# A change to a kernel

A Trainium2 kernel in raw Bass. Each change is traced through the code before it is run; then its result is given, and at the end why.

## The inputs

From the reference program:

~~~python
kernel_name = 'mk_recurrent_d4_jaxref_r8_e2b9bb'
~~~

The reference program's inputs, by name, type and shape:

~~~text
L0_attn_x: float32 [8, 256, 128]
L0_attn_qk_w: float32 [128, 256]
L0_attn_qk_b: float32 [256]
L0_attn_lepe_w: float32 [3, 128, 128]
L0_attn_lepe_b: float32 [128]
L0_ffn_in_proj_w: float32 [384, 128]
L0_ffn_in_proj_b: float32 [384]
L0_ffn_out_w: float32 [128, 128]
L0_ffn_out_b: float32 [128]
L0_ffn_ln1_g: float32 [128]
L0_ffn_ln1_b: float32 [128]
L0_ffn_router_w: float32 [8, 128]
L0_ffn_router_b: float32 [8]
L0_ffn_w1: float32 [8, 128, 128]
L0_ffn_b1: float32 [8, 128]
L0_ffn_w2: float32 [8, 128, 128]
L0_ffn_b2: float32 [8, 128]
L0_ffn_ln2_g: float32 [128]
L0_ffn_ln2_b: float32 [128]
L1_attn_ln_scale: float32 [128]
L1_attn_ln_bias: float32 [128]
L1_attn_W_hidden: float32 [128, 512]
L1_attn_b_hidden: float32 [512]
L1_attn_W_qk: float32 [128, 128]
L1_attn_b_qk: float32 [128]
L1_attn_os_weight: float32 [2, 128]
L1_attn_os_bias: float32 [2, 128]
L1_attn_W_out: float32 [256, 128]
L1_attn_b_out: float32 [128]
L1_ffn_Wr: float32 [128, 8]
L1_ffn_br: float32 [8]
L1_ffn_W1: float32 [8, 128, 512]
L1_ffn_b1: float32 [8, 512]
L1_ffn_W2: float32 [8, 512, 128]
L1_ffn_b2: float32 [8, 128]
L1_ffn_gamma: float32 [128]
L1_ffn_beta: float32 [128]
L1_ffn_token_mask: int32 [4, 256]
L2_attn_Wq: float32 [128, 128]
L2_attn_bq: float32 [128]
L2_attn_Wk: float32 [128, 128]
L2_attn_bk: float32 [128]
L2_attn_Wv: float32 [128, 128]
L2_attn_bv: float32 [128]
L2_ffn_wf: float32 [128, 128]
L2_ffn_uf: float32 [128, 128]
L2_ffn_bf: float32 [128]
L2_ffn_wi: float32 [128, 128]
L2_ffn_ui: float32 [128, 128]
L2_ffn_bi: float32 [128]
L2_ffn_wc: float32 [128, 128]
L2_ffn_uc: float32 [128, 128]
L2_ffn_bc: float32 [128]
L2_ffn_wo: float32 [128, 128]
L2_ffn_uo: float32 [128, 128]
L2_ffn_bo: float32 [128]
L2_ffn_in_c: float32 [128]
L3_attn_Wr: float32 [128, 2]
L3_attn_br: float32 [2]
L3_attn_step_bias: float32 [3]
L3_attn_ln1_g: float32 [128]
L3_attn_ln1_b: float32 [128]
L3_attn_ln2_g: float32 [128]
L3_attn_ln2_b: float32 [128]
L3_attn_ls1: float32 [128]
L3_attn_ls2: float32 [128]
L3_attn_Wqkv: float32 [128, 384]
L3_attn_Wout: float32 [128, 128]
L3_attn_Wgate: float32 [128, 128]
L3_attn_Win_ssm: float32 [128, 256]
L3_attn_conv_w: float32 [128, 1, 4]
L3_attn_conv_b: float32 [128]
L3_attn_Wout_ssm: float32 [128, 128]
L3_attn_Wg: float32 [128, 8]
L3_attn_W1: float32 [8, 128, 256]
L3_attn_W2: float32 [8, 256, 128]
L3_attn_W3: float32 [8, 128, 256]
L3_ffn_norm_scale: float32 [128]
L3_ffn_gate_w: float32 [128, 8]
L3_ffn_gate_b: float32 [8]
L3_ffn_mlp1_w: float32 [8, 128, 512]
L3_ffn_mlp1_b: float32 [8, 512]
L3_ffn_mlp2_w: float32 [8, 256, 128]
L3_ffn_mlp2_b: float32 [8, 128]
~~~

## The kernel

This version passes the check below. Parts that the changes do not touch are left out, as marked.

~~~python
import numpy as np
import concourse.bass as bass
from concourse import mybir
from concourse.alu_op_type import AluOpType as ALU
F32 = mybir.dt.float32
BF16 = mybir.dt.bfloat16
I32 = mybir.dt.int32
ACT = mybir.ActivationFunctionType
AX = mybir.AxisListType.X
P = 128
C = 128
NB, NS = 8, 256
NT = NB * NS // P
TOK = NB * NS
E = 8
EPS = 1e-5
# ... lines 17 to 20 left out
class Mark:
    def __init__(self, total, sem, step):
        self.total, self.sem, self.step = total, sem, step
        self.base = total[0]
    def up(self):
        self.total[0] += 1
        return self.sem, self.step
    def at(self, k):
        return self.sem, (self.base + k + 1) * self.step
    def now(self):
        return self.sem, self.total[0] * self.step
# ... lines 32 to 39 left out
def later(lane, idle):
    for _ in range(idle):
# ... lines 42 to 53 left out
        self.at, n = {}, 0
# ... lines 55 to 114 left out
class Net:
    def __init__(self, nc, ins, out):
        self.nc, self.ins, self.out, self.signals, self.same = nc, ins, out, {}, {}
        for same in (SAME_PE, SAME_DVE, SAME_ACT, SAME_LOAD, SAME_POOL):
            for layer in same:
                for first, name in zip(max(same, key=lambda s: len(s.split())).split(), layer.split()):
                    self.same[name] = first
        sb = self.sbuf
        self.x = sb("x", [P, NT, C])
        self.xn = sb("xn", [P, NT, C])
        self.xT = sb("xT", [P, NB, NS + 2])
        self.s = sb("s", [P, NT, C])
        self.g = sb("g", [P, NT, C])
        self.t1_ids = sb("t1", [P, NT, C + 1])
        self.t1 = self.t1_ids[:, :, 0:C]
        self.tT = sb("tT", [P, TOK])
        self.work = sb("work", [P, 10496])
        self.c = Pack(CONSTS).on(sb("consts", [P, Pack(CONSTS).width]))
        w0, r0, w1, r1, w2, r2, w3, r3 = (Pack(f) for f in (W0, R0, W1, R1, W2, R2, W3, R3))
        wts = sb("weights", [P, max(w0.width + r0.width + w1.width + r1.width, w3.width + r3.width + TOK + NT)])
        self.w0, self.r0 = w0.on(wts, 0), r0.on(wts, w0.width)
        a = w0.width + r0.width
        self.w1, self.r1 = w1.on(wts, a), r1.on(wts, a + w1.width)
        self.w3, self.r3 = w3.on(wts, 0), r3.on(wts, w3.width)
        w2s = sb("weights2", [P, w2.width + r2.width])
        self.w2, self.r2 = w2.on(w2s, 0), r2.on(w2s, w2.width)
        a = w3.width + r3.width
        self.beyond = wts[:, a:a + TOK + NT]
        self.stats = sb("stats", [P, NT, 6])
        self.v = [sb(f"small{i}", [P, NT]) for i in range(15)]
        self.k8 = [sb(f"byexpert{i}", [P, NT, E]) for i in range(8)]
        self.e8 = [sb(f"experts{i}", [P, E]) for i in range(4)]
        self.routes = [(sb(f"idx{n}", [P, 4, NT], I32), sb(f"gates{n}", [P, 2, NT]), sb(f"expert_of{n}", [1, TILES], I32))
                       for n in range(2)]
        self.scrap = sb("scrap", [P, 1])
# ... lines 150 to 156 stand in the diff
        self.zero = sb("zero", [P, C + 1])
        self.bf16_ones = sb("bf16_ones", [P, 128])[:, :]
        self.expert_number = sb("expert_number", [1, TILES], I32)
        self.keep = sb("keep", [P, NT])
        self.back_to = sb("back_to", [P, 2 * TILES], I32)
        self.norm_factor = sb("norm_factor", [P, 4, NT])
        self.banks = nc.alloc_psum_tensor("banks", [P, 8 * 512], F32)
        dt = nc.dram_tensor
        tiles = (24, 1, 40, 40)
        self.xs = [dt(f"xs{n}", (t * P, C + (n != 1)), F32, kind="Internal").ap() for n, t in enumerate(tiles)]
        self.ys = [dt(f"ys{n}", (t * P, C), F32, kind="Internal").ap() for n, t in enumerate((16, 32, 32, 32))]
        self.rows = dt("rows", (TOK, C), F32, kind="Internal").ap()
        self.parts = [dt(f"{n}_parts", (3 * 8, NB, 16 * NS), BF16, kind="Internal").ap() for n in "qk"]
        self.D, self.A, self.G = self.sig("dve_step"), self.sig("act_step"), self.sig("pool_step")
    def sbuf(self, name, shape, dt=F32):
        return self.nc.alloc_sbuf_tensor(name, shape, dt)
    def sig(self, name, step=1):
        name = self.same.get(name, name)
        if name not in self.signals:
            self.signals[name] = ([0], self.nc.alloc_semaphore(f'{len(self.signals)}_{name}'))
        return Mark(*self.signals[name], step)
    def bank(self, i, n=512):
        return self.banks[:, i * 512:i * 512 + n]
    def xT_tile(self, t):
        return self.xT[:, t // 2, 1 + 128 * (t % 2):129 + 128 * (t % 2)]
    def run(self, *stages):
        weave(*[s.pe() for s in stages])
        weave(*[s.dve() for s in stages])
        weave(*[s.act() for s in stages])
        weave(*[s.pool() for s in stages])
        weave(*[s.sp() for s in stages])
class Stage:
    def __init__(self, n):
        self.n, self.c, nc = n, n.c, n.nc
        self.tensor, self.vector, self.scalar, self.gpsimd, self.sync = nc.tensor, nc.vector, nc.scalar, nc.gpsimd, nc.sync
        self.D, self.A, self.G = n.D, n.A, n.G
# ... lines 193 to 213 left out
        return later(self.stage.act(), self.idle)
    def pool(self):
        return self.stage.pool()
    def sp(self):
        return later(self.stage.sp(), self.idle)
class Start(Stage):
    def setup(self):
        n = self.n
        n.x_in = [n.sig(f"x_in{q}", 16) for q in range(4)]
        n.c_in, n.zeroed, n.edge = n.sig("consts_in", 16), n.sig("zeroed"), n.sig("edge")
        n.w_in = {w: n.sig(f"{w}_in", 16) for w in ("w0", "r0", "w1", "r1", "w2", "r2", "w3", "r3")}
        n.cleared = [n.sig(f"cleared{i}", 16) for i in range(4)]
    def load(self, name, pack, rows=False):
        dst, src = pack.tensor[:, pack.start:pack.start + pack.width], self.n.ins[name]
        self.sync.dma_start(dst, src.broadcast_to((P, pack.width)) if rows else src).then_inc(*self.n.w_in[name].up())
    def sp(self):
        n, sp = self.n, self.sync
        x = n.ins["x"].rearrange("(t p) c -> p t c", p=P)
        for q in range(4):
            sp.dma_start(n.x[:, 4 * q:4 * q + 4, :], x[:, 4 * q:4 * q + 4, :]).then_inc(*n.x_in[q].up())
        sp.dma_start(self.c.tensor[:, :], n.ins["consts"]).then_inc(*n.c_in.up())
        self.load("w0", n.w0)
        self.load("r0", n.r0, True)
        sp.wait_ge(*n.zeroed.at(0))
        for i, tiles in enumerate((24, 32, 40, 40)):
            sp.dma_start((n.ys if i == 1 else n.xs)[i].rearrange("(t p) c -> p t c", p=P),
                         grow(n.zero[:, 0:C + (i != 1)], tiles)).then_inc(*n.cleared[i].up())
        self.load("w1", n.w1)
        self.load("r1", n.r1, True)
        self.load("w2", n.w2)
        self.load("r2", n.r2, True)
# ... lines 245 to 254 stand in the diff
    def setup(self):
        pass
    def sp(self):
        n, sp = self.n, self.sync
        sp.wait_ge(*n.gate_made.at(3))
        self.load("w3", n.w3)
        self.load("r3", n.r3, True)
# ... lines 262 to 279 stand in the diff
        self.src, self.dst, self.source, self.gain, self.bias, self.free = src, dst, source, gain, bias, free
        super().__init__(n)
# ... lines 282 to 287 stand in the diff
            return self.gained_d.at(0) if t < 11 else self.gained_p.at(0)
        return self.rows_a.at(t // 3) if t % 3 == 2 else self.rows_d.at(t - t // 3)
    def tile(self, t):
        for s in self.source(t):
            self.vector.wait_ge(*s)
    def dve(self):
        n, v, D, st = self.n, self.vector, self.D, self.n.stats
        diff, both, q, var, rstd, nmr = (n.v[i][:, :] for i in range(6))
        for t in self.tiles:
            self.tile(t)
            v.bn_stats(st[:, t, :], self.src[:, t, :]).then_inc(*D.up())
            yield
        v.wait_ge(*D.now())
        v.tensor_tensor(diff, st[:, :, 1], st[:, :, 4], ALU.subtract).then_inc(*D.up())
        v.tensor_tensor(both, st[:, :, 1], st[:, :, 4], ALU.add)
        v.tensor_tensor(q, st[:, :, 2], st[:, :, 5], ALU.add)
        v.wait_ge(*D.now())
        v.tensor_tensor(diff, diff, diff, ALU.mult).then_inc(*D.up())
# ... lines 306 to 313 stand in the diff
        for s in self.free:
            v.wait_ge(*s)
        v.wait_ge(*self.factors.at(0))
        for t in range(NT):
            if t % 3 != 2:
                v.tensor_scalar(self.dst[:, t, :], self.src[:, t, :], rstd[:, t:t + 1], nmr[:, t:t + 1], ALU.mult,
                                ALU.add).then_inc(*self.rows_d.up())
                yield
        if self.gain is not None:
            d = self.dst[:, 0:11, :]
            v.wait_ge(*self.rows_d.at(10))
            v.wait_ge(*self.rows_a.at(4))
            v.tensor_tensor(d, d, grow(self.gain, 11), ALU.mult).then_inc(*D.up())
            v.wait_ge(*D.now())
            v.tensor_tensor(d, d, grow(self.bias, 11), ALU.add).then_inc(*self.gained_d.up())
        yield
# ... lines 330 to 335 stand in the diff
        for t in range(2, NT, 3):
            a.activation(self.dst[:, t, :], self.src[:, t, :], ACT.Identity, bias=nmr[:, t:t + 1],
                         scale=rstd[:, t:t + 1]).then_inc(*self.rows_a.up())
            yield
    def pool(self):
        if self.gain is not None:
            g, G, d = self.gpsimd, self.G, self.dst[:, 11:NT, :]
            g.wait_ge(*self.rows_d.at(10))
            g.wait_ge(*self.rows_a.at(4))
            g.tensor_tensor(d, d, grow(self.gain, NT - 11), ALU.mult).then_inc(*G.up())
            g.wait_ge(*G.now())
            g.tensor_tensor(d, d, grow(self.bias, NT - 11), ALU.add).then_inc(*self.gained_p.up())
        yield
class Norms(Stage):
    def __init__(self, n, once, twice, source):
        self.once, self.twice, self.source = once, twice, source
        super().__init__(n)
# ... lines 353 to 358 stand in the diff
        if self.once is not None:
            return self.rows_a.at(t)
        return self.rows_a.at(t // 3) if t % 3 == 2 else self.rows_d.at(t - t // 3)
    def late_done(self, t):
        return self.rows_a.at(NT // 3 + t)
    def factor(self, which, t):
        f = self.n.norm_factor
        return f[:, which, t:t + 1], f[:, 2 + which, t:t + 1]
    def on_dve(self, dst, which, t):
        rstd, nmr = self.factor(which, t)
        self.vector.tensor_scalar(dst[:, t, :], self.n.x[:, t, :], rstd, nmr, ALU.mult, ALU.add).then_inc(*self.rows_d.up())
    def on_act(self, dst, which, t):
        rstd, nmr = self.factor(which, t)
        self.scalar.activation(dst[:, t, :], self.n.x[:, t, :], ACT.Identity, bias=nmr, scale=rstd).then_inc(*self.rows_a.up())
    def late(self, t):
        self.on_act(self.n.xn, 0, t)
# ... lines 375 to 382 stand in the diff
            v.bn_stats(st[:, t, :], n.x[:, t, :]).then_inc(*D.up())
        yield
        v.wait_ge(*D.now())
        v.tensor_tensor(diff, st[:, :, 1], st[:, :, 4], ALU.subtract).then_inc(*D.up())
        v.tensor_tensor(both, st[:, :, 1], st[:, :, 4], ALU.add)
        v.tensor_tensor(q, st[:, :, 2], st[:, :, 5], ALU.add)
        v.wait_ge(*D.now())
        v.tensor_tensor(diff, diff, diff, ALU.mult).then_inc(*D.up())
        v.wait_ge(*D.now())
        v.tensor_scalar(q, q, 1.0 / C, EPS, ALU.mult, ALU.add).then_inc(*D.up())
# ... lines 393 to 400 stand in the diff
        yield
        v.wait_ge(*self.factors.at(0))
        for t in range(NT):
            if self.once is not None:
                self.on_dve(self.once, 0, t)
            elif t % 3 != 2:
# ... lines 407 to 412 stand in the diff
                self.on_act(self.twice, 1, t)
        yield
class Turn(Stage):
    def __init__(self, n, src, dst, source, gain=None, bias=None, free=(), banks=(0, 1, 2, 3), pe_free=(), by_dve=(0, 2)):
        self.src, self.dst, self.source, self.gain, self.bias = src, dst, source, gain, bias
        self.by_dve = () if gain is not None else by_dve
        self.free, self.use_banks, self.pe_free = free, banks, pe_free
        super().__init__(n)
    def setup(self):
        n = self.n
        self.turned, self.out_d, self.out_a = n.sig("turned"), n.sig("turned_out_d"), n.sig("turned_out_a")
    def done(self, q):
        if q in self.by_dve:
            return self.out_d.at(self.by_dve.index(q))
        return self.out_a.at([p for p in range(4) if p not in self.by_dve].index(q))
    def pe(self):
        n, pe = self.n, self.tensor
        for s in self.pe_free:
            pe.wait_ge(*s)
        for q in range(4):
            ps = n.bank(self.use_banks[q])
            for p in range(q):
                if self.use_banks[p] == self.use_banks[q]:
                    pe.wait_ge(*self.done(p))
            for r in range(4):
                pe.wait_ge(*self.source(4 * q + r))
                ins = pe.transpose(ps[:, r * 128:(r + 1) * 128], self.src[:, 4 * q + r, :], self.c["ident"])
            ins.then_inc(*self.turned.up())
            yield
    def shaped(self, q):
        d, ps = self.dst(q), self.n.bank(self.use_banks[q])
# ... lines 444 to 489 left out
class Router(Stage):
# ... lines 491 to 507 left out
    def dve_top2(self, lg):
        n, v, D = self.n, self.vector, self.D
        io, u, low, l2 = grow(self.c["iota8"], NT), n.k8[3][:, :, :], n.v[8][:, :], n.k8[4][:, :, :]
        cur = lg
        v.wait_ge(*self.lg.at(0))
        for i in range(2):
            m, oh = n.v[6 + i][:, :], n.k8[1 + i][:, :, :]
# ... lines 515 to 529 left out
    def dve_pair_softmax(self, w1, w2):
        n, v, D, t = self.n, self.vector, self.D, self.n.v[9][:, :]
# ... lines 532 to 537 left out
        v.reciprocal(w1, w1).then_inc(*D.up())
# ... lines 539 to 544 left out
    def pe_prefix(self, k, marks, bank):
        pe, ps = self.tensor, self.n.bank(bank)
        flat = marks[:, :, :].rearrange("p t e -> p (t e)")
        pe.wait_ge(*self.asked.at(k))
        pe.matmul(ps[:, 0:128], self.c["before"], flat, start=True, stop=True)
        pe.matmul(ps[:, 128:256], self.c["ones"], flat, start=True, stop=True).then_inc(*self.summed.up())
    def dve_prefix(self, k, out, bank):
        n, v, D, ps = self.n, self.vector, self.D, self.n.bank(bank)
        tot = n.k8[5][:, :, :].rearrange("p t e -> p (t e)")
        incl = n.k8[7][:, :, :].rearrange("p t e -> p (t e)")
# ... lines 555 to 564 left out
    def dve_place(self, oh, values, out):
        v, D, u = self.vector, self.D, self.n.k8[3][:, :, :]
# ... lines 567 to 570 left out
    def dve_slots(self, ohs, route, bank, pause=0):
        n, v, D = self.n, self.vector, self.D
        idx, gates, expert_of = n.routes[route]
        if len(ohs) == 2:
            v.wait_ge(*D.now())
            v.tensor_tensor(n.k8[4][:, :, :], ohs[0][:, :, :], ohs[1][:, :, :], ALU.add).then_inc(*self.asked.up())
        at = n.k8[6][:, :, :]
        for _ in range(pause):
            yield
        self.dve_prefix(0, at, bank)
        cnt = n.k8[7][:, :, :].rearrange("p t e -> p (t e)").rearrange("p (e t) -> p e t", t=NT)[:, :, NT - 1]
# ... lines 582 to 584 left out
        v.tensor_scalar(n.ei[:, :], n.ei[:, :], 7, 7, ALU.logical_shift_right, ALU.logical_shift_left).then_inc(*D.up())
# ... lines 586 to 603 left out
        v.tensor_scalar(expert_of[:, :], n.tile_n[:, :], float(E - 1), 128.0, ALU.min, ALU.mult).then_inc(*self.tiles.up())
        if self.numbered:
            v.tensor_scalar(n.expert_number[:, :], n.tile_n[:, :], float(E - 1), None, ALU.min).then_inc(*self.tiles.up())
class Dispatch(Stage):
# ... lines 608 to 615 left out
    def pool(self):
# ... lines 617 to 620 left out
        for k in range(NT * self.fan):
# ... lines 622 to 625 left out
            if k == NT and self.ids is not None:
                g.wait_ge(*self.sent.at(NT - 1))
                g.tensor_scalar(self.ids, self.ids, float(TOK), None, ALU.add).then_inc(*self.G.up())
# ... lines 629 to 653 left out
class Ready(Stage):
    def __init__(self, n, function):
        self.function = function
        super().__init__(n)
    def act(self):
        a, n = self.scalar, self.n
        a.wait_ge(*self.A.now())
        a.activation(n.scrap[:, :], n.scrap[:, :], self.function).then_inc(*self.A.up())
        yield
class TurnedGate(Stage):
# ... lines 664 to 666 left out
    def setup(self):
        n = self.n
        self.turned, self.silu, self.back, self.made = (n.sig(f"gate_{s}") for s in ("turned", "silu", "back", "made"))
        n.gate_made = self.made
    def done(self, t):
        return self.made.at(t // 4)
# ... lines 673 to 685 left out
    def act(self):
        n, a = self.n, self.scalar
        for q in range(4):
            a.wait_ge(*self.turned.at(q))
            a.activation(n.tT[:, q * 512:(q + 1) * 512], n.bank(q), ACT.Silu, bias=self.bias, scale=self.gain).then_inc(*self.silu.up())
        yield
    def dve(self):
        n, v, D = self.n, self.vector, self.D
        for q in range(5):
# ... lines 695 to 698 left out
            if q:
                v.wait_ge(D.sem, D.total[0] - (q < 4))
                x = n.x[:, 4 * q - 4:4 * q, :]
                v.tensor_tensor(x, x, n.g[:, 4 * q - 4:4 * q, :], ALU.add).then_inc(*self.made.up())
        yield
class Experts(Stage):
# ... lines 705 to 708 left out
        self.xs, self.ys, self.sources, self.w1, self.w2, self.route, self.before = xs, ys, sources, weights1, weights2, route, before
        super().__init__(n)
    RETURNS, gain, bias = 8, 1.0, 0.0
    def setup(self):
# ... lines 713 to 719 left out
        at = [0]
# ... lines 721 to 723 left out
        self.rows, self.hT, self.hm, self.ha, self.at_ = ([part(w) for _ in range(4)]
                                                          for w in (C + 1, C, self.F, self.F, self.F))
        self.yb = [part(C) for _ in range(self.RETURNS)]
# ... lines 727 to 796 left out
    def act(self):
# ... lines 798 to 813 left out
        if self.A.total[0]:
            a.wait_ge(*self.A.now())
        a.activation(self.n.scrap[:, :], self.n.scrap[:, :], self.BUSY).then_inc(*self.A.up())
# ... lines 817 to 875 left out
class GeluExperts(Experts):
# ... lines 877 to 939 left out
    def act(self):
# ... lines 941 to 952 left out
        a.wait_ge(*self.A.now())
        a.activation(self.n.scrap[:, :], self.n.scrap[:, :], self.BUSY).then_inc(*self.A.up())
# ... lines 955 to 987 left out
class FullExperts(Stage):
# ... lines 989 to 992 left out
    def setup(self):
# ... lines 994 to 998 left out
        w, flat = n.work, [a[:, :, :].rearrange("p t c -> p (t c)") for a in (n.g, n.t1_ids)]
        self.rows = [flat[k // NT][:, k % NT * 128:k % NT * 128 + 128] for k in range(20)]
# ... lines 1001 to 1010 left out
        at = 0
# ... lines 1012 to 1049 left out
    def act(self):
# ... lines 1051 to 1053 left out
        if self.A.total[0]:
            a.wait_ge(*self.A.now())
        a.activation(n.scrap[:, :], n.scrap[:, :], ACT.Gelu).then_inc(*self.A.up())
# ... lines 1057 to 1064 left out
    def dve(self):
# ... lines 1066 to 1076 left out
        for e in range(E + 1):
            turned(e + 1)
            if e:
# ... lines 1080 to 1082 left out
                for r, (k, p, last, _) in enumerate(self.answers(m)):
# ... lines 1084 to 1101 left out
class HeadsAttention(Stage):
    PROJ = (("k", 0), ("k", 1), ("q", 0), ("k", 2), ("k", 3), ("q", 1), ("q", 2), ("q", 3))
    def setup(self):
        n = self.n
        (self.proj, self.v_mm, self.used, self.out_d, self.made_d, self.shifted, self.soft, self.out_a, self.vals, self.exped, self.ctx,
         self.made_p, self.based) = (n.sig(f"mha_{s}") for s in (
             "projected", "v_mm", "used", "q_out", "made", "shifted", "softmax", "k_out", "values", "exp", "context",
# ... lines 1109 to 1121 left out
    def made(self, k):
        before = sum(self.pooled(i) for i in range(k))
# ... lines 1124 to 1135 left out
    def pe(self):
# ... lines 1137 to 1150 left out
        for k in range(32):
            prod = self.prods[k % 6]
            pe.wait_ge(*self.made(k))
# ... lines 1154 to 1170 left out
    def make(self, eng, k, made):
# ... lines 1172 to 1180 left out
        eng.tensor_tensor(*self.product(k)).then_inc(*made.up())
    def dve(self):
        n, v, D = self.n, self.vector, self.D
# ... lines 1184 to 1195 left out
        for g in range(2):
# ... lines 1197 to 1206 left out
            v.reciprocal(self.sm, self.sm).then_inc(*D.up())
# ... lines 1208 to 1211 left out
    def act(self):
# ... lines 1213 to 1223 left out
        for g in range(2):
            a.wait_ge(*self.shifted.at(g))
            a.activation(self.sc[g], self.sc[g], ACT.Exp, scale=float(np.float32(8.0) ** np.float32(-0.5))).then_inc(*self.exped.up())
# ... lines 1227 to 1244 left out
class LinearFeatures(Stage):
# ... lines 1246 to 1248 left out
    def setup(self):
# ... lines 1250 to 1252 left out
        at = [3600]
# ... lines 1254 to 1256 left out
        self.e, self.r, self.uek, self.rotk = ([part(512) for _ in range(2)] for _ in range(4))
# ... lines 1258 to 1321 left out
        n, v, D, c = self.n, self.vector, self.D, self.c
# ... lines 1323 to 1392 left out
class LinearRows(Stage):
# ... lines 1394 to 1418 left out
    def dve(self):
        n, v, D = self.n, self.vector, self.D
        heads = lambda a: a.rearrange("p (r h e) -> p r h e", r=4, e=16)
        rows = lambda a: a.rearrange("p (r c) -> p r c", c=C)
        for _ in range(4):
            yield
        for j in range(4):
# ... lines 1426 to 1428 left out
            v.reciprocal(self.zz, self.zz).then_inc(*D.up())
# ... lines 1430 to 1435 left out
            for _ in range(5):
# ... lines 1437 to 1459 left out
class Route0(Router):
# ... lines 1461 to 1464 left out
    def pe(self):
        n = self.n
        self.pe_logits(lambda t: n.tT[:, t * 128:(t + 1) * 128], n.w0["router"], self.free + [self.turn.done(q) for q in range(4)], 4)
        self.pe_prefix(0, n.k8[1], 5)
        yield
    def dve(self):
        n, v, D = self.n, self.vector, self.D
        lg, io, oh = n.k8[0][:, :, :], grow(self.c["iota8"], NT), n.k8[1][:, :, :]
# ... lines 1473 to 1476 left out
        self.dve_place(n.k8[2][:, :, :], io, i2)
# ... lines 1478 to 1483 left out
        yield from self.dve_slots([n.k8[1]], 0, 5)
# ... lines 1485 to 1489 left out
        n, v, D = self.n, self.vector, self.D
# ... lines 1491 to 1499 left out
class SumNorm(Norm):
    def tile(self, t):
        n, v, D = self.n, self.vector, self.D
        for s in self.source(t):
            v.wait_ge(*s)
        v.tensor_tensor(n.t1[:, t, :], n.t1[:, t, :], n.g[:, t, :], ALU.add).then_inc(*D.up())
        v.wait_ge(*D.now())
def layer0(n):
    n.run(Start(n))
    n.norm0 = Norm(n, n.x, n.xn, lambda t: [n.x_in[t // 4].at(0)])
    n.run(n.norm0)
    n.turn = Turn(n, n.xn, lambda q: n.xT[:, 2 * q:2 * q + 2, 1:1 + NS], n.norm0.done, free=[n.edge.at(0)], pe_free=[n.c_in.at(0)])
    n.run(n.turn)
    heads = HeadsAttention(n)
    n.run(heads)
    out = HeadsOut(n, heads)
    norm = Norm(n, n.t1, n.t1, lambda t: [out.added.at(t)])
    n.run(out, norm)
    conv = LocalConv(n, out)
    n.run(conv)
    n.turn = Turn(n, n.t1, lambda q: n.tT[:, q * 512:(q + 1) * 512], norm.done, n.w0["ln1_g"], n.w0["ln1_b"], free=[out.mm.at(NT - 1)])
    n.run(n.turn)
    route = Route0(n, [conv.s.at(1)])
    n.run(route)
    sent = Dispatch(n, "0", n.t1_ids, n.xs[0], 0, 1, [n.cleared[0].at(0), route.placed.at(0)], ids=n.t1_ids[:, :, C])
    features = LinearFeatures(n, route.asked.at(0))
    n.run(sent, features)
    experts = GeluExperts(n, n.xs[0], n.ys[0], [sent.done(), route.tiles.at(1), features.kv.at(3)], n.w0["w1"], n.w0["w2"], n.w0["b1"],
                          n.r0["b2"], n.w0["ln1_g"], n.w0["ln1_b"], 0)
    experts.turn_banks, experts.y_banks, experts.mid_bank = (2,), (7,), 3
    rows = LinearRows(n, features, conv)
    gained = GainRows(n, sent)
# ... lines 1532 to 1540 stand in the diff
class SquaredAttention(Stage):
    def __init__(self, n, lane, batches, late):
        self.lane, self.batches, self.late = lane, batches, late
        super().__init__(n)
    def setup(self):
        n, lane = self.n, self.lane
        (self.gate_mm, self.v_mm, self.qk_mm, self.v, self.v_silu, self.qk, self.k, self.gate, self.scores, self.relu, self.a, self.av, self.gated,
         self.out_mm, self.rows) = (n.sig(f"square{lane}_{s}") for s in (
             "gate_mm", "v_mm", "qk_mm", "v", "v_silu", "qk", "k", "gate", "scores", "relu", "a", "av", "gated", "out_mm", "rows"))
        wk = n.work[:, 2816 * lane:2816 * lane + 2816]
        self.vb, self.uT = wk[:, 0:512], wk[:, 512:1024]
        self.qkb, self.qT, self.kk = wk[:, 1024:1280], wk[:, 1280:1536], wk[:, 1536:1792]
        self.ab, self.ogT = wk[:, 1792:2304], wk[:, 2304:2816]
        self.banks = [n.bank(3 * lane + i) for i in range(3)]
    def done(self):
        return self.rows.at(len(self.batches) - 1)
    def pe(self):
        return later(self.pe_steps(), self.late)
    def dve(self):
        return later(self.dve_steps(), self.late)
    def act(self):
        return later(self.act_steps(), self.late)
    def pe_steps(self):
        n, pe, w1 = self.n, self.tensor, self.n.w1
        b0, b1, b2 = self.banks
        for q in range(4):
            pe.wait_ge(*n.inner.done(q))
        for i, b in enumerate(self.batches):
            tT = n.tT[:, b * NS:(b + 1) * NS]
            if i:
                pe.wait_ge(*self.rows.at(i - 1))
            pe.matmul(b2[:, 0:NS], w1["qk"], tT, start=True, stop=True).then_inc(*self.qk_mm.up())
# ... lines 1573 to 1599 left out
    def act_steps(self):
        a, w1 = self.scalar, self.n.w1
        b0, b1, b2 = self.banks
        for i, b in enumerate(self.batches):
# ... lines 1604 to 1606 left out
            a.activation(self.qkb, b2[:, 0:NS], ACT.Silu, bias=w1["qk_b"]).then_inc(*self.qk.up())
# ... lines 1608 to 1613 left out
            for f in range(2):
                ins = a.activation(self.uT[:, f * NS:(f + 1) * NS], b0[:, f * NS:(f + 1) * NS], ACT.Silu, bias=w1["gate_b"][:, f:f + 1])
# ... lines 1616 to 1622 left out
            a.activation(self.vb, self.vb, ACT.Silu).then_inc(*self.v_silu.up())
# ... lines 1624 to 1650 left out
class RowMap(Stage):
# ... lines 1652 to 1655 left out
    def setup(self):
        n, T = self.n, 2 * NT
        self.tiles, self.rows, self.slots, self.mm, self.made = (n.sig(f"map_{s}") for s in ("tiles", "rows", "slots", "mm", "made"))
        flat, t1 = n.work[:, 6656:8704], n.t1_ids[:, :, :].rearrange("p t c -> p (t c)")
        self.low = flat.bitcast(BF16).rearrange("p (k s) -> p k s", k=T)
        self.hit = t1[:, 0:T * self.TILES // 2].bitcast(BF16).rearrange("p (k n) -> p k n", k=T)
        both = t1[:, 384:384 + T * self.TILES].bitcast(BF16).rearrange("p (k x n) -> p k x n", k=T, x=2)
        self.both, self.flat = both, t1[:, 384:384 + T * self.TILES].bitcast(BF16)
        self.ints, self.floats = t1[:, 1152:1216].bitcast(I32), t1[:, 1216:1280]
# ... lines 1665 to 1667 left out
    def pe(self):
# ... lines 1669 to 1671 left out
        for k in range(2 * NT):
            if k % 8 == 0:
                pe.wait_ge(*self.slots.at(k // 8))
            ins = pe.matmul(n.bank(6, 2 * self.TILES), self.low[:, k, :], self.flat[:, 2 * k * self.TILES:2 * (k + 1) * self.TILES], start=(k == 0),
# ... lines 1676 to 1683 left out
    def dve(self):
        n, v, D, T, N = self.n, self.vector, self.D, 2 * NT, self.TILES
# ... lines 1686 to 1688 left out
        v.tensor_scalar(self.ints[:, 0:T], idx, 7, None, ALU.logical_shift_right).then_inc(*D.up())
# ... lines 1690 to 1711 left out
        v.tensor_scalar(self.row, self.to, TOK - 1, None, ALU.bitwise_and).then_inc(*self.made.up())
        yield
class Route1(Router):
    CAP = (TOK * 5 + 4 * E - 1) // (4 * E)
    def setup(self):
# ... lines 1717 to 1725 left out
        (self.base, self.cand, self.step) = (w[:, 9984 + i:9985 + i].bitcast(I32) for i in range(3))
        self.count, self.hit = (w[:, 9988 + i:9989 + i] for i in range(2))
        self.two, self.thr16 = w[:, 9992:9994].bitcast(I32), w[:, 9994:10010].bitcast(I32)
    def spread(self, t):
        return self.n.t1[:, t:t + 8, :].rearrange("p t (e m) -> p t e m", m=16)
    def pe(self):
# ... lines 1732 to 1757 left out
        self.pe_prefix(1, n.k8[4], 6)
        yield from later(self.map.pe(), 3)
    def act(self):
# ... lines 1761 to 1767 left out
        a.activation(self.spread(8), n.k8[0][:, 8:16, :].unsqueeze(3).broadcast_to((P, 8, E, 16)), ACT.Copy).then_inc(*self.spread_a.up())
# ... lines 1769 to 1774 left out
    def dve(self):
        n, v, D, c, CAP = self.n, self.vector, self.D, self.c, self.CAP
        idx, gates, _ = n.routes[0]
        g, oh = [gates[:, 0, :], gates[:, 1, :]], [n.k8[1][:, :, :], n.k8[2][:, :, :]]
        val, u, thr = n.k8[0][:, :, :], n.k8[3][:, :, :], n.ei[:, :]
# ... lines 1780 to 1796 left out
        v.tensor_copy(self.spread(0), n.k8[0][:, 0:8, :].unsqueeze(3).broadcast_to((P, 8, E, 16))).then_inc(*self.spread_d.up())
# ... lines 1798 to 1806 left out
        for s in range(8):
# ... lines 1808 to 1814 left out
            v.tensor_scalar(self.hit, self.count, float(CAP), None, ALU.is_ge).then_inc(*self.reached.up())
            yield
            v.wait_ge(*self.counted.at(s))
            v.tensor_scalar(step if s else base, n.bank(7, 1), float(16 ** (7 - s)), None, ALU.mult).then_inc(*D.up())
# ... lines 1819 to 1823 left out
        v.tensor_scalar(self.two[:, 0:1], base, 16, None, ALU.logical_shift_right).then_inc(*D.up())
# ... lines 1825 to 1835 left out
        over, tie, both = n.k8[4][:, :, :], n.tie[:, :, :], n.chosen[:, :, :]
# ... lines 1837 to 1846 left out
        v.tensor_scalar(part2, n.bank(7, E), -1.0, float(CAP), ALU.mult, ALU.add)
        rank = n.k8[6][:, :, :]
# ... lines 1849 to 1880 left out
        yield
class WeightedNorm(Norm):
    def tile(self, t):
        n, v, D = self.n, self.vector, self.D
        g = [n.routes[0][1][:, i, t:t + 1] for i in range(2)]
        for s in self.source(t):
            v.wait_ge(*s)
        v.scalar_tensor_tensor(out=n.t1[:, t, :], in0=n.t1[:, t, :], scalar=g[0], in1=n.xn[:, t, :], op0=ALU.mult,
                               op1=ALU.add).then_inc(*D.up())
        v.wait_ge(*D.now())
        v.scalar_tensor_tensor(out=n.t1[:, t, :], in0=n.g[:, t, :], scalar=g[1], in1=n.t1[:, t, :], op0=ALU.mult,
                               op1=ALU.add).then_inc(*D.up())
        v.wait_ge(*D.now())
def normed(n, before):
    norm = Norm(n, n.x, n.xn, lambda t: [before.done(t)])
    n.run(norm)
    n.turn = Turn(n, n.xn, lambda q: n.xT[:, 2 * q:2 * q + 2, 1:1 + NS], norm.done)
    n.run(n.turn)
    return norm
def layer1(n, before):
    norms = Norms(n, n.xn, n.t1, lambda t: [before.done(t)])
    n.run(norms)
    n.turn = Turn(n, n.xn, lambda q: n.xT[:, 2 * q:2 * q + 2, 1:1 + NS], norms.once_done, banks=(4, 5, 6, 7), by_dve=(0, 1, 2, 3))
    n.run(n.turn)
    n.inner = Turn(n, n.t1, lambda q: n.tT[:, q * 512:(q + 1) * 512], norms.twice_done, n.w1["ln_g"], n.w1["ln_b"])
    n.run(n.inner)
    kept = KeepRows(n, [norms.once_done(NT - 1)])
    n.run(kept)
    route = Route1(n)
    lanes = [SquaredAttention(n, lane, range(lane, NB, 2), lane) for lane in range(2)]
    n.run(route, *lanes)
    experts = FullExperts(n, n.ys[1], [lane.done() for lane in lanes], [n.cleared[1].at(0), kept.kept.at(0), route.map.made.at(0)], route.map)
# ... lines 1913 to 1921 stand in the diff
class RotaryAttention(Stage):
    def __init__(self, n, lane, batches):
        self.lane, self.batches = lane, batches
        super().__init__(n)
    def setup(self):
        n, lane = self.n, self.lane
        (self.qk_mm, self.v_mm, self.qk, self.vv, self.scores, self.max, self.exp, self.p_t, self.pT, self.rcp, self.out_mm,
         self.rows) = (n.sig(f"rotary{lane}_{s}") for s in ("qk_mm", "v_mm", "qk", "v", "scores", "max", "exp", "p_turned", "pT",
                                                             "reciprocal", "out_mm", "rows"))
        wk = n.work[:, 512 + 2304 * lane:512 + 2304 * (lane + 1)]
        self.qT, self.kT, self.vb = wk[:, 0:256], wk[:, 256:512], wk[:, 512:768]
        self.pr, self.pTb, self.st = wk[:, 768:1280], wk[:, 1280:1792], wk[:, 1792:1800]
        self.banks = [n.bank(2 * lane), n.bank(2 * lane + 1)]
    def done(self):
        return self.rows.at(len(self.batches) - 1)
    def pe(self):
        n, pe, w2 = self.n, self.tensor, self.n.w2
        b0, b1 = self.banks
        for q in range(4):
            pe.wait_ge(*n.turn.done(q))
        pe.wait_ge(*n.rotated.at(0))
        for i, b in enumerate(self.batches):
            X = n.xT[:, b, 1:1 + NS]
            if i:
                pe.wait_ge(*self.rows.at(i - 1))
            pe.matmul(b0[:, 0:NS], n.work[:, 0:128], X, start=True, stop=True)
            pe.matmul(b0[:, NS:2 * NS], n.work[:, 128:256], X, start=True, stop=True).then_inc(*self.qk_mm.up())
            for r in range(2):
                ins = pe.matmul(b1[:, r * 128:(r + 1) * 128], n.xT_tile(2 * b + r), w2["wv"], start=True, stop=True)
            ins.then_inc(*self.v_mm.up())
            yield
            pe.wait_ge(*self.qk.at(i))
# ... lines 1954 to 1972 left out
    def dve(self):
        n, v, D, st = self.n, self.vector, self.D, self.st
        b0, b1 = self.banks
        for i, b in enumerate(self.batches):
# ... lines 1977 to 1991 left out
            v.reciprocal(st[:, 6:8], st[:, 4:6]).then_inc(*self.rcp.up())
# ... lines 1993 to 2033 left out
class Recurrence(Stage):
# ... lines 2035 to 2037 left out
    def setup(self):
        n = self.n
        self.gate_mm, self.gates, self.state, self.out_mm, self.half, self.y, self.z, self.gT, self.back, self.made = (
            n.sig(f"recurrence_{s}") for s in ("gate_mm", "gates", "state", "out_mm", "half", "y", "z", "added", "back", "made"))
# ... lines 2042 to 2090 left out
    def done(self, t):
        return self.made.at(t // 4)
# ... lines 2093 to 2109 left out
    def dve(self):
        n, v, D = self.n, self.vector, self.D
# ... lines 2112 to 2128 left out
        for k in range(8):
# ... lines 2130 to 2133 left out
            for q in ((0,), (1,), (2,), (), (), (3,))[k - 2] if k >= 2 else ():
# ... lines 2135 to 2140 left out
                v.scalar_tensor_tensor(out=x, in0=g, scalar=0.5, in1=x, op0=ALU.mult, op1=ALU.add).then_inc(*self.made.up())
# ... lines 2142 to 2154 left out
    recurrence.after = [before.done(0), before.done(NT - 1)]
# ... lines 2156 to 2161 left out
    fill.after = [recurrence.done(NT - 1)]
# ... lines 2163 to 2236 left out
        v, D, mp, m = self.vector, self.D, self.mparts[half], self.n.bank(bank)[0:16, 0:128]
# ... lines 2238 to 2337 left out
class HeadFill(Stage):
    def sp(self):
# ... lines 2340 to 2342 left out
        sp.wait_ge(*n.zeroed.at(0))
# ... lines 2344 to 2358 left out
class FirstMaxima(Stage):
# ... lines 2360 to 2377 left out
    def sp(self):
        for _ in range(2):
# ... lines 2380 to 2383 left out
class ConvWeights(Stage):
    def setup(self):
        n = self.n
        self.made = n.sig("gates3_edge")
        self.taps = [n.xn[:, m, :] for m in range(4)]
        self.gate_w = n.e8[3][:, :]
    def pool(self):
# ... lines 2391 to 2395 left out
        for m in range(4):
            g.tensor_tensor(self.taps[m], n.w3["ssm"][:, 0:128], n.r3["conv_w"][:, 128 * m:128 * m + 128], ALU.mult).then_inc(*self.made.up())
        g.tensor_scalar(self.gate_w, n.w3["gate_w"], n.w3["norm"], None, ALU.mult).then_inc(*self.made.up())
        for w in ("ssm_out", "attn_out"):
            g.tensor_tensor(n.w3[w], n.w3[w], n.r3["ls1"], ALU.mult).then_inc(*self.made.up())
        yield
class Gates3(Stage):
    def setup(self):
# ... lines 2404 to 2410 left out
        flat = n.xn[:, :, :].rearrange("p t c -> p (t c)")
        self.sgb, self.zb, self.xcb = (flat[:, 512 * i:512 * i + 512] for i in (1, 2, 3))
    def pe(self):
# ... lines 2414 to 2422 left out
        pe.wait_ge(*n.conv.made.at(3))
        for j in range(4):
# ... lines 2425 to 2438 left out
            pe.wait_ge(*n.conv.made.at(6))
# ... lines 2440 to 2479 left out
        n, v, D, w3, r3 = self.n, self.vector, self.D, self.n.w3, self.n.r3
# ... lines 2481 to 2516 left out
class RouteFfn(Router):
# ... lines 2518 to 2523 left out
    def pe(self):
        n = self.n
        yield
        n_in = [n.inner.plain_done(q) for q in range(4)] + [n.conv.made.at(4)]
# ... lines 2528 to 2530 left out
        self.pe_prefix(0, n.k8[4], 0)
# ... lines 2532 to 2542 left out
    def dve(self):
        n, v, D, r3 = self.n, self.vector, self.D, self.n.r3
        lg = n.k8[0][:, :, :]
# ... lines 2546 to 2551 left out
        yield from self.dve_slots([n.k8[1], n.k8[2]], 1, 0, 2)
class HeadsSoftmax(Stage):
# ... lines 2554 to 2617 left out
    def dve(self):
# ... lines 2619 to 2622 left out
        for s in range(128 + 9):
# ... lines 2624 to 2629 left out
            if m >= 0 and m % 8 == 7 and m < 128:
# ... lines 2631 to 2633 left out
                v.reciprocal(dn, s4[:, :, :, :, 8]).then_inc(*self.D.up())
# ... lines 2635 to 2652 left out
    def act(self):
# ... lines 2654 to 2656 left out
        a.wait_ge(*self.A.now())
        a.activation(n.scrap[:, :], n.scrap[:, :], ACT.Exp).then_inc(*self.A.up())
        for s in range(128 + 9):
            if s < 128:
# ... lines 2661 to 2663 left out
                a.activation(h.PT[s % 8], bank(2 + s % 3), ACT.Exp, scale=float(np.float32(8.0) ** np.float32(-0.5))).then_inc(*h.exp.up())
# ... lines 2665 to 2680 left out
    def pool(self):
# ... lines 2682 to 2686 left out
        def some(k):
            for _ in range(k):
# ... lines 2689 to 2720 left out
class Blend(Stage):
# ... lines 2722 to 2724 left out
    def setup(self):
        n = self.n
        self.based, self.gated, self.made, self.gated_d, self.made_d = (
            n.sig(f"blend_{s}") for s in ("based", "gated", "made", "gated_d", "d"))
    def done(self, t):
        return self.made.at(t // 2) if t < 14 else self.made_d.at(t - 14)
# ... lines 2731 to 2734 left out
    def rows(self, b):
# ... lines 2736 to 2743 left out
        g.tensor_tensor(s_, s_, t_, ALU.add).then_inc(*self.made.up())
# ... lines 2745 to 2760 left out
class Route3(Router):
# ... lines 2762 to 2764 left out
    def pe(self):
        n = self.n
        self.pe_logits(lambda t: n.tT[:, t * 128:(t + 1) * 128], n.w3["router"], [n.turn.done(q) for q in range(4)], 4)
        self.pe_prefix(0, n.k8[4], 6)
        yield
    def act(self):
        n, a = self.n, self.scalar
        lg, p2 = n.k8[0][:, :, :], n.v[1][:, :]
# ... lines 2773 to 2777 left out
    def dve(self):
        n, v, D = self.n, self.vector, self.D
        lg, gates = n.k8[0][:, :, :], n.routes[0][1]
# ... lines 2781 to 2788 left out
        v.reciprocal(Z, Z).then_inc(*D.up())
# ... lines 2790 to 2796 left out
        v.reciprocal(sm, sm).then_inc(*D.up())
# ... lines 2798 to 2800 left out
        yield from self.dve_slots([n.k8[1], n.k8[2]], 0, 6)
class FfnExperts(Experts):
    F, NF, TILES, BUSY, RETURNS = 512, 2, 39, ACT.Silu, 24
# ... lines 2804 to 2819 left out
    def act_mid(self, n):
# ... lines 2821 to 2824 left out
        a.activation(self.ha[u][:, 256:512], self.hm[u][:, 0:256], ACT.Silu, scale=self.ALPHA).then_inc(*self.mid.up())
# ... lines 2826 to 2836 left out
class SiluExperts(Experts):
    F, NF, TILES, BUSY, RETURNS = 512, 2, 39, ACT.Silu, 24
# ... lines 2839 to 2842 left out
    def act_mid(self, n):
# ... lines 2844 to 2847 left out
        a.activation(self.hm[u][:, 0:256], self.n.bank(2 + u, 256), ACT.Silu).then_inc(*self.mid.up())
# ... lines 2849 to 2856 left out
class FfnGate(Stage):
# ... lines 2858 to 2863 left out
    def dve(self):
        n, v, D = self.n, self.vector, self.D
        gates = n.routes[1][1]
        for _ in range(self.idle):
# ... lines 2868 to 2895 left out
    def act(self):
        n, a = self.n, self.scalar
        for _ in range(self.idle):
            yield
        for q in range(4):
            for _ in range(4):
                yield
            a.wait_ge(*self.ffn.at(4 * q + 3))
            a.activation(n.g[:, 4 * q:4 * q + 4, :], n.g[:, 4 * q:4 * q + 4, :], ACT.Silu).then_inc(*self.silu.up())
            yield
class Ending(Stage):
# ... lines 2907 to 2909 left out
    def setup(self):
        n = self.n
        self.first, self.made = n.sig("end_first"), n.sig("end_rows")
# ... lines 2913 to 2919 left out
    def dve(self):
        n, v, D = self.n, self.vector, self.D
        gate = n.routes[0][1][:, 1, :]
        for q in range(4):
# ... lines 2924 to 2931 left out
            v.tensor_tensor(a(n.x), a(n.x), a(n.t1), ALU.add).then_inc(*self.made.up())
            yield
    def sp(self):
        n, sp = self.n, self.sync
        for q in range(4):
            sp.wait_ge(*self.made.at(q))
# ... lines 2938 to 2980 left out
    before = layer0(n)
    before = layer1(n, before)
    n.run(Load3(n))
    before = layer2(n, before)
# ... lines 2985 to 3019 left out
def lay_out(a):
# ... lines 3021 to 3024 left out
    A, B = g("L0_attn_"), g("L0_ffn_")
    o["w0"] = packed(W0, {
        "q": A("qk_w")[:, :C][:, even_first], "k": A("qk_w")[:, C:][:, even_first],
        "lepe": T(A("lepe_w"), (1, 0, 2)).reshape(C, 384), "qkv": B("in_proj_w").T, "out": B("out_w").T,
        "router": B("router_w").T, "q_b": A("qk_b")[:C][even_first][:, None], "k_b": A("qk_b")[C:][even_first][:, None],
# ... lines 3030 to 3033 left out
    o["r0"] = packed(R0, {"lepe_b": A("lepe_b"), "out_b": B("out_b"), "ln1_g": B("ln1_g"),
                          "ln1_b": B("ln1_b"), "router_b": B("router_b"),
                          "b2": B("b2")})
    A, B = g("L1_attn_"), g("L1_ffn_")
    o["w1"] = packed(W1, {
        "hidden": A("W_hidden"), "qk": A("W_qk"), "out": T(A("W_out").reshape(2, C, C), (1, 0, 2)).reshape(C, 256),
        "router": B("Wr"), "ln_g": A("ln_scale")[:, None], "ln_b": A("ln_bias")[:, None], "qk_b": A("b_qk")[:, None],
        "b1": T(B("b1").reshape(E, 4, C), (2, 0, 1)).reshape(C, 32), "osw": A("os_weight").T, "gate_b": A("b_hidden")[256:].reshape(2, C).T, "gamma": B("gamma")[:, None], "beta": B("beta")[:, None], "osb": A("os_bias").T, "w1": T(B("W1"), (1, 0, 2)).reshape(C, 4096),
        "w2": T(B("W2").reshape(E, 4, C, C), (2, 0, 1, 3)).reshape(C, 4096)})
    o["r1"] = packed(R1, {"hidden_b": A("b_hidden"), "out_b": A("b_out"), "router_b": B("br"), "b2": B("b2")})
    A, B = g("L2_attn_"), g("L2_ffn_")
    o["w2"] = packed(W2, {
        "wq": A("Wq"), "wk": A("Wk"), "wv": A("Wv").T, "wf": B("wf").T, "wi": B("wi").T, "wc": B("wc").T,
        "uf": B("uf").T, "ui": B("ui").T, "uc": B("uc").T, "wo": B("wo").T, "uo": B("uo").T,
        "bq": A("bq")[:, None], "bk": A("bk")[:, None], "bf": B("bf")[:, None], "bi": B("bi")[:, None],
        "bc": B("bc")[:, None], "bo": B("bo")[:, None], "c0": B("in_c")[:, None]})
    o["r2"] = packed(R2, {"bv": A("bv")})
    A, B = g("L3_attn_"), g("L3_ffn_")
    qkv = A("Wqkv")
    w13 = np.stack([T(A("W1"), (1, 0, 2)), T(A("W3"), (1, 0, 2))], axis=2).reshape(C, 4096)
    halves = np.r_[0:512:2, 1:512:2]
    o["w3"] = packed(W3, {
        "q": qkv[:, 0:C], "k": qkv[:, C:2 * C], "v": qkv[:, 2 * C:], "gate": A("Wgate"),
        "ssm": A("Win_ssm"), "ssm_out": A("Wout_ssm"), "attn_out": A("Wout"), "halt": A("Wr"), "router": A("Wg"),
        "gate_w": B("gate_w"), "ln_g": A("ln1_g")[:, None], "ln_b": A("ln1_b")[:, None],
        "norm": B("norm_scale")[:, None], "ln2_g": A("ln2_g")[:, None], "ln2_b": A("ln2_b")[:, None], "conv_b": A("conv_b")[:, None], "w13": w13,
        "w2": T(A("W2").reshape(E, 2, C, C), (2, 0, 1, 3)).reshape(C, 2048),
        "mlp1": T(B("mlp1_w")[:, :, halves], (1, 0, 2)).reshape(C, 4096),
        "mlp2": T(B("mlp2_w").reshape(E, 2, C, C), (2, 0, 1, 3)).reshape(C, 2048)})
    o["r3"] = packed(R3, {"ls1": A("ls1"), "ls2": A("ls2"),
                          "halt_b": A("br"), "step_b": A("step_bias"), "conv_w": A("conv_w").reshape(C, 4).T, "gate_b": B("gate_b"),
# ... lines 3065 to 3076 left out
~~~

## The check

Each version is built for the chip and then run in the instruction-level simulator with its race detector on. The run must end, and the outputs must be finite and agree with the reference within bounds. A version can fail by a data race, a semaphore race, a deadlock, NaN or inf, wrong values, a read of memory that it has not written, or a refusal by the build. The simulator fills memory that was never written with NaN and refuses most reads of bytes that still belong to an earlier tile. The race detector takes semaphore waits and drains, with what follows from them, as order. Queue order serves between TensorE's matmuls and transposes, except in the row-tile case below; on another engine it does not order a compute instruction's write after an earlier compute instruction's read, whatever the distance. It also counts as data races, when nothing orders them, two engines on one PSUM bank and 32-partition quadrant, reads included; two matmuls from different row tiles of one tiling mode into one bank and quadrant; and two Pool instructions in which different Q7 cores both read or both write the same 16 partitions, the cores being counted from each operand's start partition. A wait on an engine's compute instruction covers its earlier compute instructions. Most reads of SBUF or PSUM bytes last written under another tensor's name are refused, padding included.

## Change 1, to the kernel above

~~~diff
--- before.py
+++ after.py
@@ -150,7 +150,6 @@
         self.tile_f = sb("tile_f", [1, TILES, E])
         self.tile_n = sb("tile_n", [1, TILES])
         self.ei = sb("ei", [P, E], I32)
-        self.vi = sb("vi", [P, NT], I32)
         self.digits = sb("digits", [P, 8], I32)
         self.tie = sb("tie", [P, NT, E])
         self.chosen = sb("chosen", [P, NT, E])
@@ -245,10 +244,10 @@
         yield
     def pool(self):
         n, g = self.n, self.gpsimd
+        g.memset(n.scrap[:, :], 0.0)
         g.memset(n.zero[:, 0:C], 0.0)
         g.memset(n.bf16_ones, float(np.array(0x3F803F80, np.uint32).view(np.float32)))
         g.memset(n.zero[:, C:C + 1], NOWHERE).then_inc(*n.zeroed.up())
-        g.memset(n.scrap[:, :], 0.0)
         g.memset(n.xT[:, :, :], 0.0).then_inc(*n.edge.up())
         yield
 class Load3(Start):
@@ -262,18 +261,21 @@
         yield
     def pool(self):
         yield
-def rsqrt_steps(v, D, out, var, t, vi):
+def rsqrt_steps(v, D, out, var, t, root):
+    v.wait_ge(*root)
+    v.reciprocal(out, out).then_inc(*D.up())
     v.wait_ge(*D.now())
-    v.tensor_scalar(vi, var.bitcast(I32), 1, None, ALU.logical_shift_right).then_inc(*D.up())
+    v.tensor_tensor(t, out, out, ALU.mult).then_inc(*D.up())
     v.wait_ge(*D.now())
-    v.tensor_scalar(out.bitcast(I32), vi, -1.0, float(0x5F3759DF), ALU.mult, ALU.add).then_inc(*D.up())
-    for _ in range(3):
-        v.wait_ge(*D.now())
-        v.tensor_tensor(t, out, out, ALU.mult).then_inc(*D.up())
-        v.wait_ge(*D.now())
-        v.scalar_tensor_tensor(out=t, in0=t, scalar=-0.5, in1=var, op0=ALU.mult, op1=ALU.mult).then_inc(*D.up())
-        v.wait_ge(*D.now())
-        v.scalar_tensor_tensor(out=out, in0=t, scalar=1.5, in1=out, op0=ALU.add, op1=ALU.mult).then_inc(*D.up())
+    v.scalar_tensor_tensor(out=t, in0=t, scalar=-0.5, in1=var, op0=ALU.mult, op1=ALU.mult).then_inc(*D.up())
+    v.wait_ge(*D.now())
+    v.scalar_tensor_tensor(out=out, in0=t, scalar=1.5, in1=out, op0=ALU.add, op1=ALU.mult).then_inc(*D.up())
+def act_root(n, out, var, made, root):
+    a = n.nc.scalar
+    a.wait_ge(*(n.A.now() if n.A.total[0] else n.zeroed.at(0)))
+    a.activation(n.scrap[:, :], n.scrap[:, :], ACT.Sqrt).then_inc(*n.A.up())
+    a.wait_ge(*made)
+    a.activation(out, var, ACT.Sqrt).then_inc(*root.up())
 class Norm(Stage):
     tiles = range(NT)
     def __init__(self, n, src, dst, source, gain=None, bias=None, free=()):
@@ -282,6 +284,7 @@
     def setup(self):
         n = self.n
         self.factors, self.rows_d, self.rows_a = n.sig("norm_factors"), n.sig("norm_rows_d"), n.sig("norm_rows_a")
+        self.variance, self.root = n.sig("norm_variance"), n.sig("norm_root")
         self.gained_d, self.gained_p = n.sig("norm_gained_d"), n.sig("norm_gained_p")
     def done(self, t):
         if self.gain is not None:
@@ -306,8 +309,8 @@
         v.wait_ge(*D.now())
         v.tensor_scalar(q, q, 1.0 / C, EPS, ALU.mult, ALU.add).then_inc(*D.up())
         v.wait_ge(*D.now())
-        v.scalar_tensor_tensor(out=var, in0=diff, scalar=0.25, in1=q, op0=ALU.mult, op1=ALU.add).then_inc(*D.up())
-        rsqrt_steps(v, D, rstd, var, n.v[10][:, :], n.vi[:, :])
+        v.scalar_tensor_tensor(out=var, in0=diff, scalar=0.25, in1=q, op0=ALU.mult, op1=ALU.add).then_inc(*self.variance.up())
+        rsqrt_steps(v, D, rstd, var, n.v[10][:, :], self.root.at(0))
         v.wait_ge(*D.now())
         v.scalar_tensor_tensor(out=nmr, in0=both, scalar=-0.5, in1=rstd, op0=ALU.mult, op1=ALU.mult).then_inc(*self.factors.up())
         yield
@@ -330,6 +333,8 @@
     def act(self):
         n, a = self.n, self.scalar
         rstd, nmr = n.v[4], n.v[5]
+        act_root(n, rstd[:, :], n.v[3][:, :], self.variance.at(0), self.root)
+        yield
         for s in self.free:
             a.wait_ge(*s)
         a.wait_ge(*self.factors.at(0))
@@ -353,6 +358,9 @@
     def setup(self):
         n = self.n
         self.factors, self.rows_d, self.rows_a = n.sig("norm_factors"), n.sig("norm_rows_d"), n.sig("norm_rows_a")
+        self.variance, self.root = n.sig("norm_variance"), n.sig("norm_root")
+        flat = [n.k8[i][:, 0:4, :].rearrange("p t e -> p (t e)") for i in (5, 6)]
+        self.var, self.scratch, self.rstd = flat[0], flat[1], n.norm_factor[:, 0:2, :].rearrange("p k t -> p (k t)")
     def once_done(self, t):
         return self.rows_d.at(t)
     def twice_done(self, t):
@@ -375,8 +383,7 @@
     def dve(self):
         n, v, D, st = self.n, self.vector, self.D, self.n.stats
         diff, both, q = (n.v[i][:, :] for i in range(3))
-        flat = [n.k8[i][:, 0:4, :].rearrange("p t e -> p (t e)") for i in (5, 6, 7)]
-        var, f = flat[0], n.norm_factor
+        var, f = self.var, n.norm_factor
         for t in range(NT):
             for s in self.source(t):
                 v.wait_ge(*s)
@@ -393,8 +400,8 @@
         v.wait_ge(*D.now())
         v.scalar_tensor_tensor(out=var[:, 0:NT], in0=diff, scalar=0.25, in1=q, op0=ALU.mult, op1=ALU.add).then_inc(*D.up())
         v.wait_ge(*D.now())
-        v.tensor_scalar(var[:, NT:2 * NT], var[:, 0:NT], 1.0 + EPS, -EPS, ALU.mult, ALU.add).then_inc(*D.up())
-        rsqrt_steps(v, D, f[:, 0:2, :].rearrange("p k t -> p (k t)"), var, flat[1], flat[2].bitcast(I32))
+        v.tensor_scalar(var[:, NT:2 * NT], var[:, 0:NT], 1.0 + EPS, -EPS, ALU.mult, ALU.add).then_inc(*self.variance.up())
+        rsqrt_steps(v, D, self.rstd, var, self.scratch, self.root.at(0))
         v.wait_ge(*D.now())
         v.scalar_tensor_tensor(out=f[:, 2:4, :], in0=grow(both, 2), scalar=-0.5, in1=f[:, 0:2, :], op0=ALU.mult,
                                op1=ALU.mult).then_inc(*self.factors.up())
@@ -407,6 +414,8 @@
                 self.on_dve(self.twice, 1, t)
         yield
     def act(self):
+        act_root(self.n, self.rstd, self.var, self.variance.at(0), self.root)
+        yield
         self.scalar.wait_ge(*self.factors.at(0))
         for t in range(NT):
             if self.once is not None or t % 3 == 2:
@@ -1532,9 +1541,9 @@
     n.run(experts, rows, gained)
     got = Back(n, [n.g], n.ys[0], experts.done() + [rows.done()], "first")
     n.run(got)
-    n.run(Ready(n, ACT.Silu))
     norm = SumNorm(n, n.t1, n.g, lambda t: [got.done(t)])
     n.run(norm)
+    n.run(Ready(n, ACT.Silu))
     gate = TurnedGate(n, norm.done, n.w0["ln2_g"], n.w0["ln2_b"])
     n.run(gate)
     return gate
@@ -1913,9 +1922,9 @@
     n.run(experts)
     got = Back(n, [n.t1, n.g], n.ys[1], experts.done(), "full")
     n.run(got)
-    n.run(Ready(n, ACT.Silu))
     norm = WeightedNorm(n, n.t1, n.g, lambda t: [got.done(t)])
     n.run(norm)
+    n.run(Ready(n, ACT.Silu))
     gate = TurnedGate(n, norm.done, n.w1["gamma"], n.w1["beta"])
     n.run(gate)
     return gate
~~~

### Trace

1. The hunks in order.
 - SBUF tensor `vi` ([P, NT] I32) is dropped.
 - The `scrap` memset moves ahead of the `zero` memsets on Pool.
 - `rsqrt_steps` loses the shift seed and three Newton rounds. It waits on `root`, takes a reciprocal in place and runs one Newton round.
 - `act_root` is new: a `Sqrt` on `scrap` (semaphore A), then a `Sqrt` from `var` to `out`, incrementing `root`.
 - `Norm.setup` gains `variance` and `root`.
 - `Norm.dve` increments `variance` instead of D on the var write, and passes `self.root.at(0)`.
 - `Norm.act` starts with `act_root` on `v[4]` and `v[3]`, then a yield.
 - `Norms` gets the same in setup, dve and act, with `k8[5]`, `k8[6]` and `norm_factor[:, 0:2, :]`. `k8[7]` is no longer used there.
 - `layer0` and `layer1` move `Ready(n, ACT.Silu)` after the norm.

2. Is `scrap` written before its first ACT read? In the first Norm only `Start` has run, and its printed methods give ACT no work. `n.A.total[0]` is therefore 0 and the wait is `n.zeroed.at(0)`. Pool now issues scrap, zero[0:C], bf16_ones, then zero[C], which increments `zeroed`. A wait on an engine's compute instruction covers its earlier compute instructions, so scrap is covered. In the old order this wait would not have covered scrap, which explains the move. `zero` and `bf16_ones` stay before `zeroed` for the sp stores.

3. Later writers of `scrap`: `Ready`, the experts and `HeadsSoftmax` all print a wait on `A.now()` and increment A. `act_root` from the second norm on waits `A.now()` too, so the in-place writes on ACT form a chain. The values start at 0, and the printed functions (Sqrt, Gelu, Silu, Exp) keep a nonnegative value nonnegative, so `Sqrt` meets no negative argument there.

4. Norm, first trip. DVE writes `var` (`v[3]`) and increments `variance`, 0 to 1. ACT holds `wait_ge(variance, 1)`, then `activation(out, var, ACT.Sqrt)` raises `root` to 1. DVE holds `wait_ge(root, 1)`, then `v.reciprocal(out, out)` on bytes ACT completed. Each later step increments D and is followed by `D.now()`: t = out*out; t = -0.5*t*var; out = (t+1.5)*out. The caller waits `D.now()` before forming `nmr`. Write and read are ordered at each link. The lost `D.now()` after `var` is replaced by `root`, which follows from `variance`.

5. Second Norm of the program: `sig` returns a Mark whose base is the total at setup. All increments of the first norm are emitted by then (`n.run(n.norm0)` came earlier), so base = 1 and `at(0)` means 2 for both new signals. `norm_variance` is incremented only on DVE and `norm_root` only on ACT, so neither wait can be met by mixed increments. Layer1's `Norms` uses the same names with the base moved on, again after earlier norms were emitted.

6. ACT now writes `v[4]`. Could the previous norm still be reading it? DVE row reads (`rstd[:, t:t + 1]`) precede the new `variance` increment on the same engine, and the wait covers them. ACT's own row reads (t = 2, 5, ..., 14) need more than queue order. They increment `rows_a`, and the first Turn's `pe.wait_ge(*self.source(...))` waits through t = 14. The next norm's DVE waits `out.added`, downstream of that transposed data, and `variance` follows it. The other printed norms have the same shape, with `got.done` or `before.done` as source.

7. `Norms` buffers: `k8[5][:, 0:4, :]` is 4*8 = 32 = 2*NT columns, and `norm_factor[:, 0:2, :]` is 2*16 = 32, so shapes agree. `var[:, 0:NT]` is waited with D before the second half is written, and that half increments `variance`, so ACT's read of 32 columns is covered. The Router reuses `k8[5]` on DVE only after DVE passed `root`, so ACT's read is finished. In layer1, ACT reads of `norm_factor` come after `factors`, which follows the last Newton write.

8. Can DVE and ACT wait on each other for ever? In `n.run(out, norm)` the norm's ACT lane formerly blocked in its first step on `factors`; it now blocks there on `variance`, which DVE posts earlier. The new edge is DVE waiting on ACT's root. ACT must reach `act_root` past only those `HeadsOut` steps woven earlier. DVE's root wait comes after all 16 `out.added` waits, so those steps would have to need DVE work behind the norm to close a cycle. `HeadsOut` lines are left out, so this is not fully shown. The runs with a norm alone (norm0, SumNorm, WeightedNorm, Norms, `normed`) have no such interleaving: everything ahead on ACT was emitted before the norm.

9. `Ready` after the norm: it waits `A.now()`, which counts the norm's scrap Sqrt, and touches only scrap. TurnedGate waits its own marks. No consumer of `Ready` is moved.

10. Accuracy: the Trainium skill's activation page measures sqrt at up to 58 ULP in [1, 2), with a loose generation budget. For a seed with relative error e, one Newton step leaves about 1.5e², far below fp32 level at 58 ULP. EPS keeps the first variance positive. The second is var*(1+EPS)-EPS = v(1+EPS)+EPS², positive apart from fp32 rounding at v near 0, which ordinary rows do not approach.

11. Legality: `Sqrt` is a ScalarE function; its operands are fp32 SBUF and start at partition 0. `reciprocal` on VectorE is used elsewhere in this file. SBUF shrinks by `vi`. Two semaphores are added, against the 256 on the core, of which some are reserved; the total is not printable because most `sig` calls and the `SAME_*` tables are left out. No printed line still uses `n.vi`; unseen callers of `rsqrt_steps` cannot be checked.

12. Weighing: no printed access is left unordered. The riskiest new access is ACT's write of `rstd`, closed by `a.wait_ge(*made)` before it and `v.wait_ge(*root)` after it. What remains is the semaphore budget and the weaving with `HeadsOut`, neither shown to fail. The forecast is that the version passes.

Verdict before the run: it passes the check (chance of passing: 85 in 100).

### Result

The version passed the check. It also gave the right result on a Trainium2 chip.

## Why change 1 passed

A near version failed with a data race:

~~~text
RaceCondition: Single-core race (core 0)
WRITE(scrap) without proper synchronization with prior op WRITE(scrap) which is Activation instruction #1, but this WRITE is only synchronized with Activation instructions through #0.
Prior Instruction I-134 : ACT Activation out=[dt.float32@scrap_set:[[1, 128], [1, 1]]] in=[dt.float32@scrap_set:[[1, 128], [1, 1]], 0, 1, 0] func=ActivationFunctionType.Sqrt  update:S[1_act_step]++1
Current Instruction I-52 :  PL Memset out=[dt.float32@scrap_set:[[1, 128], [1, 1]]] mode=Const constant=0 
~~~

From that version to this one:

~~~diff
--- before.py
+++ after.py
@@ -245,8 +245,8 @@
     def pool(self):
         n, g = self.n, self.gpsimd
+        g.memset(n.scrap[:, :], 0.0)
         g.memset(n.zero[:, 0:C], 0.0)
         g.memset(n.bf16_ones, float(np.array(0x3F803F80, np.uint32).view(np.float32)))
         g.memset(n.zero[:, C:C + 1], NOWHERE).then_inc(*n.zeroed.up())
-        g.memset(n.scrap[:, :], 0.0)
         g.memset(n.xT[:, :, :], 0.0).then_inc(*n.edge.up())
         yield
@@ -273,6 +273,5 @@
 def act_root(n, out, var, made, root):
     a = n.nc.scalar
-    if n.A.total[0]:
-        a.wait_ge(*n.A.now())
+    a.wait_ge(*(n.A.now() if n.A.total[0] else n.zeroed.at(0)))
     a.activation(n.scrap[:, :], n.scrap[:, :], ACT.Sqrt).then_inc(*n.A.up())
     a.wait_ge(*made)
~~~

The first `act_root` is the weak place. When it is emitted for `n.norm0`, the printed code has issued nothing on `act_step`, so `A.now()` would be a wait for 0, and `if n.A.total[0]` emits none. In the near version the `Sqrt` on `scrap` therefore had no wait behind it, while Pool's memset of `scrap` stood after the one that increments `zeroed`.

The message names exactly that pair: I-134, `Activation` with `Sqrt` and `S[1_act_step]++1`, against I-52, the Pool `Memset` of `scrap`.

Two lines cure it together. `a.wait_ge(*(n.A.now() if n.A.total[0] else n.zeroed.at(0)))` gives the first activation a Pool wait, and the moved `g.memset(n.scrap[:, :], 0.0)` puts the memset before the instruction that increments `zeroed`. The deciding rule comes from the check's text: a wait on an engine's compute instruction covers its earlier compute instructions, hence not its later ones. Either line alone would leave the memset uncovered by the first `Sqrt`'s wait; that was not run.

In the kernel before the change the memset was also late, but `edge`, raised by the next memset, covers it. `n.turn` takes `free=[n.edge.at(0)]`, and `scrap` is first used much later; the lines joining the two are left out, so that protection is likely.

The new `rstd` path is ordered by `variance` to ACT and `root` back to DVE.

The trace in hindsight. The forecast was right. Step 2 decided it: it found `n.A.total[0]` to be 0 at the first norm, the fallback to `n.zeroed.at(0)`, and that the old memset order would not have been covered. The near run, with neither the wait nor the move, shows the two writes of `scrap` unordered; the wait without the move was not run. Step 8 rested on left-out `HeadsOut` lines; the pass shows that the weave there does not deadlock. Step 11 could not total the semaphores or see all callers of `rsqrt_steps`; the successful build and run settle both. Step 10's accuracy argument is borne out within the check's bounds, and the chip run also gave the right result. Step 5 took the two new names as unshared without the `SAME_*` tables; the pass shows no semaphore race there.

To carry over. When a change makes an engine use a shared scratch buffer earlier, check that the first use waits on a semaphore raised at or after the initialising write; a guard that skips the wait while a counter is 0 leaves that first use unordered unless another wait of that engine covers the write.
